# A change to a kernel

A Trainium2 kernel in Tile. Each change is traced through the code before it is run; then its result is given, and at the end why.

## The inputs

From the reference program:

~~~python
kernel_name = 'mk_adj_preln_d2_adj_512_32636e'
def setup_inputs(seed: int = 0):
    np.random.seed(seed)
    _w = jnp.asarray
    def _rec_inputs():
        import jax
        import jax.numpy as jnp
        _gk = jax.random.key(seed)
        x = 7.22e-05 + 1 * jax.random.normal(jax.random.fold_in(_gk, 1), (64, 256, 512), jnp.float32)
        _w = (1.0 + jnp.arange(256, dtype=jnp.float32)) ** -0.5
        _w = _w / _w.mean()
        _pij = jnp.clip(0.015625 * _w[:, None] * _w[None, :], 0.0, 1.0)
        _a = jax.random.uniform(jax.random.fold_in(_gk, 2), (256, 256)) < _pij
        _a = jnp.logical_or(_a, jnp.eye(256, dtype=bool))
        adj = _a.astype(jnp.int32)
        return x, adj
    x, adj = _rec_inputs()
    def _L0_gnn_setup():
        import jax, jax.numpy as jnp
        import numpy as np
        B, N, D = (8, 2048, 512)
        NEG_SLOPE = 0.2
        key = jax.random.key(seed)
        k1, k2, k3, k4, k5 = jax.random.split(key, 5)
        x = jax.random.normal(k1, (B, N, D), dtype=jnp.float32)
        adj = jax.random.randint(k2, (N, N), 0, 2, dtype=jnp.int32)
        adj = jnp.maximum(adj, jnp.eye(N, dtype=jnp.int32))
        W = jax.random.normal(k3, (D, D), dtype=jnp.float32) * (1.0 / np.sqrt(D))
        a_src = jax.random.normal(k4, (D,), dtype=jnp.float32) * (1.0 / np.sqrt(D))
        a_dst = jax.random.normal(k5, (D,), dtype=jnp.float32) * (1.0 / np.sqrt(D))
        return {'x': x, 'adj': adj, 'W': W, 'a_src': a_src, 'a_dst': a_dst}
    _L0_gnn_all = _L0_gnn_setup()
    _L0_gnn_in = {k: v for k, v in _L0_gnn_all.items() if k in ('W', 'a_src', 'a_dst', )}
    del _L0_gnn_all
    def _L1_gnn_setup():
        import jax, jax.numpy as jnp
        import numpy as np
        D_MODEL = 512
        NUM_HEADS = 8
        D_HEAD = D_MODEL // NUM_HEADS
        B, N = (4, 2048)
        key = jax.random.key(seed)
        ks = jax.random.split(key, 10)
        s = 1.0 / np.sqrt(D_MODEL)
        inp = {'h': jax.random.normal(ks[0], (B, N, D_MODEL), dtype=jnp.float32), 'adj': jax.random.randint(ks[1], (N, N), 0, 2, dtype=jnp.int32), 'Wq': jax.random.uniform(ks[2], (D_MODEL, D_MODEL), jnp.float32, -s, s), 'bq': jax.random.uniform(ks[3], (D_MODEL,), jnp.float32, -s, s), 'Wk': jax.random.uniform(ks[4], (D_MODEL, D_MODEL), jnp.float32, -s, s), 'bk': jax.random.uniform(ks[5], (D_MODEL,), jnp.float32, -s, s), 'Wv': jax.random.uniform(ks[6], (D_MODEL, D_MODEL), jnp.float32, -s, s), 'bv': jax.random.uniform(ks[7], (D_MODEL,), jnp.float32, -s, s), 'Wo': jax.random.uniform(ks[8], (D_MODEL, D_MODEL), jnp.float32, -s, s), 'bo': jax.random.uniform(ks[9], (D_MODEL,), jnp.float32, -s, s)}
        return inp
    _L1_gnn_all = _L1_gnn_setup()
    _L1_gnn_in = {k: v for k, v in _L1_gnn_all.items() if k in ('Wq', 'bq', 'Wk', 'bk', 'Wv', 'bv', 'Wo', 'bo', )}
    del _L1_gnn_all
    return {
        "x": x,
        "adj": adj,
        "L0_gnn_W": _L0_gnn_in["W"],
        "L0_gnn_a_src": _L0_gnn_in["a_src"],
        "L0_gnn_a_dst": _L0_gnn_in["a_dst"],
        "L1_gnn_Wq": _L1_gnn_in["Wq"],
        "L1_gnn_bq": _L1_gnn_in["bq"],
        "L1_gnn_Wk": _L1_gnn_in["Wk"],
        "L1_gnn_bk": _L1_gnn_in["bk"],
        "L1_gnn_Wv": _L1_gnn_in["Wv"],
        "L1_gnn_bv": _L1_gnn_in["bv"],
        "L1_gnn_Wo": _L1_gnn_in["Wo"],
        "L1_gnn_bo": _L1_gnn_in["bo"],
    }
~~~

## The kernel

This version passes the check below. Parts that the changes do not touch are left out, as marked.

~~~python
from contextlib import ExitStack
from functools import partial
import concourse.bass as bass
import concourse.tile as tile
from concourse import mybir
from concourse.masks import make_identity
from concourse._compat import with_exitstack
F32 = mybir.dt.float32
I32 = mybir.dt.int32
AF = mybir.ActivationFunctionType
ALU = mybir.AluOpType
AX = mybir.AxisListType
PSUM = bass.MemoryType.PSUM
P = 128
HEADS = 8
NEG_SLOPE = 0.2
EPS = 1e-5
MASKED = -3.0e38
FLOOR = -1.0e30
GB = 1
Q = 32
END = object()
# ... lines 23 to 40 left out
):
    nc = tc.nc
    B, N, D = x.shape
    NC = N // P
    DC = D // P
    NT = GB * NC
    TOK = NT * P
    G = B // GB
    DH = D // HEADS
    HD = D // 2
    SCALE = 1.0 / DH**0.5
    assert D == 512 and N == 256 and B % GB == 0 and DH == 64
    const = ctx.enter_context(tc.tile_pool(name="const", bufs=1))
    dram = ctx.enter_context(tc.tile_pool(name="dram", bufs=1, space=bass.MemoryType.DRAM))
    x_rows = x.rearrange("b n d -> (b n) d")
    out_rows = out.rearrange("b n d -> (b n) d")
    def load_row(t, src):
        nc.gpsimd.dma_start(t, bass.AP(tensor=src.tensor, offset=src.offset, ap=[[0, P], [1, D]]))
    def load_col(t, src):
        nc.gpsimd.dma_start(t, src.rearrange("(c p) -> p c", p=P))
    ident = const.tile([P, P], F32, tag="ident", name="ident")
    make_identity(nc, ident)
    ones = const.tile([P, P], F32, tag="ones", name="ones")
    nc.gpsimd.memset(ones, 1.0)
    half = const.tile([P, 2, Q], F32, tag="half", name="half")
# ... lines 66 to 68 left out
    minus_half = const.tile([P, NT], F32, tag="minus_half", name="minus_half")
    nc.gpsimd.memset(minus_half, -0.5)
    bo_b = const.tile([P, D], F32, tag="bo_b", name="bo_b")
    cols = {
        nm: const.tile([P, DC], F32, tag=f"{nm}_c", name=f"{nm}_c") for nm in ("bv", "bq", "bk")
    }
    def token_stats(mv, x_t, nm, small):
        st = small.tile([P, 6], F32, tag="st", name=f"st{nm}")
        nc.vector.bn_stats(st, x_t)
        nc.vector.bn_aggr(mv, st)
    def inverse_std(mv, nm, small):
        ve = small.tile([P, NT], F32, tag="ve", name=f"ve{nm}")
        nc.vector.tensor_scalar_add(ve, mv[:, :, 1], EPS)
        rstd = small.tile([P, NT], F32, tag="rstd", name=f"rstd{nm}")
        nc.gpsimd.tensor_tensor(rstd, ve, minus_half, op=ALU.pow)
        return rstd
    def norm_stats(xt, nm, small):
        mv = small.tile([P, NT, 2], F32, tag="mv", name=f"mv{nm}")
        for t in range(NT):
            token_stats(mv[:, t, :], xt[:, t, :], f"{nm}_{t}", small)
        return mv, inverse_std(mv, nm, small)
    def project_rows(dst, hT, w_t, t):
        for c in range(DC):
            nc.tensor.matmul(
                dst, hT[:, c, t * P : (t + 1) * P], w_t[:, c, :], start=(c == 0), stop=(c == DC - 1)
            )
    def project_T(dst, hT, w_t, e):
        for c in range(DC):
            nc.tensor.matmul(
                dst, w_t[:, c, e * P : (e + 1) * P], hT[:, c, :], start=(c == 0), stop=(c == DC - 1)
            )
    flag = const.tile([1, 1], I32, tag="flag", name="flag")
    def bounded():
        weights = ctx_b.enter_context(tc.tile_pool(name="weights", bufs=1))
        big = ctx_b.enter_context(tc.tile_pool(name="big", bufs=1))
        work = ctx_b.enter_context(tc.tile_pool(name="work", bufs=1))
        small = ctx_b.enter_context(tc.tile_pool(name="small", bufs=3))
        ps_mm = ctx_b.enter_context(tc.tile_pool(name="ps_mm", bufs=8, space=PSUM))
        def bank(shape, name):
            return ps_mm.tile(shape, F32, tag="mm", name=name)
        B11, B21, B22, T1, T2, T3, T4N = range(7)
        def load_w(src, name):
            t = weights.tile([P, DC, D], F32, tag=name, name=name)
            nc.sync.dma_start(t, src.rearrange("(c p) e -> p c e", p=P))
            return t
        def load_quarters(src, name):
            wt = weights.tile([P, 7, DC // 2, HD], F32, tag=name, name=name)
            for slot, i, j in ((B11, 0, 0), (B21, 1, 0), (B22, 1, 1), (T3, 0, 1)):
                nc.sync.dma_start(wt[:, slot, :, :], quarter_of(src, i, j))
            return wt
        def quarter_of(src, i, j):
            return src[i * HD : (i + 1) * HD, j * HD : (j + 1) * HD].rearrange(
                "(c p) e -> p c e", p=P
            )
        def combine_w(wt):
            nc.vector.tensor_sub(wt[:, T1], wt[:, T3], wt[:, B11])
            nc.vector.tensor_sub(wt[:, T2], wt[:, B22], wt[:, T1])
            nc.vector.tensor_sub(wt[:, T3], wt[:, B22], wt[:, T3])
            nc.vector.tensor_sub(wt[:, T4N], wt[:, B21], wt[:, T2])
        def combine(a, name):
            s = work.tile([P, 4, DC // 2, P], F32, tag=name[0], name="_".join(name))
            nc.vector.tensor_add(s[:, 0], a(1, 0), a(1, 1))
            nc.vector.tensor_sub(s[:, 1], s[:, 0], a(0, 0))
            nc.vector.tensor_sub(s[:, 2], a(0, 0), a(1, 0))
            nc.vector.tensor_sub(s[:, 3], a(0, 1), s[:, 1])
            return s
        def products(a, s, name, product, read):
            plan = (
                (a(0, 0), B11),
                (s[:, 1], T2),
                (a(0, 1), B21),
                (s[:, 2], T3),
                (s[:, 0], T1),
                (a(1, 1), T4N),
                (s[:, 3], B22),
            )
            for n, (left, slot) in enumerate(plan):
                ps = bank([P, D], f"{name}_{n}")
                product(ps, left, slot)
                read(n, ps)
                yield
        def add_up(n, ps, dst, s2):
            if n == 1:
                nc.vector.tensor_add(s2, dst(0, 0), ps)
# ... lines 153 to 161 left out
            elif n == 6:
                nc.vector.tensor_add(dst(0, 1), dst(0, 1), ps)
        def product_rows(wt, dst, left, slot):
            for c in range(2):
                nc.tensor.matmul(
                    dst[:, 0:HD], left[:, c, :], wt[:, slot, c, :], start=c == 0, stop=c == 1
                )
        def product_cols(wts, dst, left, slot):
            for n, wt in enumerate(wts):
                for e in range(2):
                    at = (2 * n + e) * P
                    for c in range(2):
                        nc.tensor.matmul(
                            dst[:, at : at + P], wt[:, slot, c, e * P : (e + 1) * P], left[:, c, :],
                            start=c == 0, stop=c == 1,
                        )
        xts = {}
        def load_group(g):
            xt = big.tile([P, NT, D], F32, tag="x", name=f"x_{g}", bufs=6)
            nc.sync.dma_start(
                xt, x_rows[g * TOK : (g + 1) * TOK, :].rearrange("(t p) d -> p t d", p=P)
            )
            xts[g] = xt
        load_group(0)
        w_sb = load_w(w, "w_sb")
        a_rows = [work.tile([P, D], F32, tag=f"aT{j}", name=f"a_row_{j}", bufs=2 - j) for j in range(2)]
        load_row(a_rows[0], a_src)
        load_row(a_rows[1], a_dst)
        adj_sb = work.tile([P, NC, N], I32, tag="e1", name="adj_sb", bufs=2)
        nc.gpsimd.dma_start(adj_sb, adj.rearrange("(c p) m -> p c m", p=P))
        load_group(1)
        wq_sb = load_quarters(wqT, "wq_sb")
        wk_sb = load_quarters(wkT, "wk_sb")
        load_group(2)
        wo_sb = load_w(woT, "wo_sb")
        wv_sb = load_quarters(wvT, "wv_sb")
        for nm, src in (("bv", bv), ("bq", bq), ("bk", bk)):
            load_col(cols[nm], src)
        load_row(bo_b, bo)
        wa = [weights.tile([P, D], F32, tag=f"wa_{j}", name=f"wa_{j}") for j in range(2)]
        maskT = weights.tile([P, NC, N], F32, tag="maskT", name="maskT")
        def node_weights():
            wa_c = weights.tile([P, 2, DC], F32, tag="wa_c", name="wa_c")
            for c in range(DC):
                for j in range(2):
                    junk = work.tile([P, D], F32, tag="junk", name=f"junk_a_{j}_{c}")
                    nc.vector.scalar_tensor_tensor(
                        junk, w_sb[:, c, :], 1.0, a_rows[j], op0=ALU.mult, op1=ALU.mult,
                        accum_out=wa_c[:, j, c : c + 1],
                    )
            for j in range(2):
                pa = bank([P, D], f"pwa_{j}")
                for c in range(DC):
                    nc.tensor.transpose(
                        pa[:, c * P : (c + 1) * P], wa_c[:, j, c : c + 1].to_broadcast([P, P]), ident
                    )
                (nc.vector.tensor_copy if j else nc.scalar.copy)(wa[j], pa)
        def edge_mask():
            adj_f = work.tile([P, NC, N], F32, tag="em", name="adj_f", bufs=2)
            nc.vector.tensor_scalar(adj_f, adj_sb, 0.0, None, op0=ALU.not_equal)
            pm = bank([P, NC, N], "pmask")
            for m in range(NC):
                for c in range(NC):
                    nc.tensor.transpose(
                        pm[:, m, c * P : (c + 1) * P], adj_f[:, c, m * P : (m + 1) * P], ident
                    )
            nc.scalar.copy(maskT, pm)
        bias0 = weights.tile([P, 4], F32, tag="bias0", name="bias0")
        bias10 = weights.tile([P, 4], F32, tag="bias10", name="bias10")
        def prepare_qk():
            for n, col in enumerate((cols["bq"], cols["bk"])):
                nc.vector.tensor_copy(bias0[:, 2 * n : 2 * n + 2], col[:, 0:2])
                nc.vector.tensor_sub(bias10[:, 2 * n : 2 * n + 2], col[:, 2:4], col[:, 0:2])
            combine_w(wq_sb)
            combine_w(wk_sb)
        def output_bias():
            pb = bank([P, D], "pbias")
            for c in range(DC):
                nc.tensor.matmul(
                    pb,
                    cols["bv"][:, c : c + 1].to_broadcast([P, P]),
                    wo_sb[:, c, :],
                    start=(c == 0),
                    stop=(c == DC - 1),
                )
            nc.vector.tensor_add(bo_b, pb, bo_b)
        def constants():
            def whole(wt, src, nm):
                b12 = work.tile([P, DC // 2, HD], F32, tag="b12", name=f"b12_{nm}", bufs=2)
                nc.gpsimd.dma_start(b12, quarter_of(src, 0, 1))
                return ((wt[:, B11], b12), (wt[:, B21], wt[:, B22]))
            ok = weights.tile([P, 2 * DC + 5], F32, tag="ok", name="ok")
            diag = weights.tile([P, P], F32, tag="diag", name="diag")
# ... lines 255 to 257 left out
            rows = weights.tile([P, 2 * DC], F32, tag="rows", name="rows")
            for n in range(2):
                w_q = whole((wq_sb, wk_sb)[n], (wqT, wkT)[n], "qk"[n])
                pgs = [bank([P, P], f"pgram_{n}_{e}") for e in range(DC)]
                for e in range(DC):
# ... lines 263 to 266 left out
                gms = [
                    work.tile([P, P], F32, tag="gram", name=f"gram_{n}_{e}", bufs=DC) for e in range(DC)
# ... lines 269 to 276 left out
                gms = [
                    work.tile([P, P], F32, tag="gram", name=f"gram2_{n}_{e}", bufs=DC)
# ... lines 279 to 287 left out
                for e in range(DC):
                    j = n * DC + e
                    ab = work.tile([P, P], F32, tag="gabs", name=f"gabs_{j}")
# ... lines 291 to 293 left out
            junk = work.tile([P, D], F32, tag="junk", name="junk_b")
            sq = weights.tile([P, 4], F32, tag="sq", name="sq")
# ... lines 296 to 300 left out
            for j, src in enumerate((bq, bk)):
                row = work.tile([1, D], F32, tag="b12", name=f"brow_{j}", bufs=2)
# ... lines 303 to 310 left out
            big_v = weights.tile([P, 1], F32, tag="big_v", name="big_v")
            wv_q = whole(wv_sb, wvT, "v")
            svs = weights.tile([P, 2 * DC], F32, tag="svs", name="svs")
            for c in range(DC):
                for j in range(2):
                    sqv = work.tile([P, HD], F32, tag="junk", name=f"sqv_{c}_{j}")
# ... lines 317 to 321 left out
                yield
            nc.vector.tensor_reduce(big_v, svs, AX.X, ALU.add)
            nc.vector.tensor_scalar(
                ok[:, 2 * DC + 4 : 2 * DC + 5], big_v, 1.0e8, None, op0=ALU.is_le
            )
            okm = weights.tile([P, 1], F32, tag="okm", name="okm")
            nc.vector.tensor_reduce(okm, ok, AX.X, ALU.min)
            yield
            pk = bank([1, 1], "pok")
            nc.tensor.matmul(pk, okm, ones[:, 0:1], start=True, stop=True)
            nc.vector.tensor_scalar(flag, pk, P - 0.5, None, op0=ALU.is_lt)
        nodes, edges, sums0, lefts, norms, qkv, vs, outs = {}, {}, {}, {}, {}, {}, {}, {}
        def normalize0(g):
            xt = xts[g]
            mv, rstd = norm_stats(xt, f"0_{g}", small)
            nmr = small.tile([P, NT], F32, tag="nmr", name=f"nmr_{g}")
            yield
            nc.vector.scalar_tensor_tensor(
                nmr, mv[:, :, 0], -1.0, rstd, op0=ALU.mult, op1=ALU.mult
            )
            h = big.tile([P, NT, D], F32, tag="h", name=f"h_{g}", bufs=2)
            es = small.tile([P, NT], F32, tag="es", name=f"es_{g}")
            ed = small.tile([P, NT], F32, tag="ed", name=f"ed_{g}")
            for t in range(NT):
                nc.scalar.activation(
                    h[:, t, :], xt[:, t, :], AF.Relu, bias=nmr[:, t : t + 1], scale=rstd[:, t : t + 1]
                )
            yield
            for t in range(NT):
                for dst, a in ((es, 0), (ed, 1)):
                    junk = work.tile([P, D], F32, tag="junk", name=f"junk_{g}_{t}")
                    nc.vector.scalar_tensor_tensor(
                        junk, h[:, t, :], 1.0, wa[a], op0=ALU.mult, op1=ALU.mult,
                        accum_out=dst[:, t : t + 1],
                    )
            edl = small.tile([P, NT], F32, tag="edl", name=f"edl_{g}")
            nc.vector.tensor_scalar_mul(edl, ed, NEG_SLOPE)
            nodes[g] = h, es, ed, edl
            yield
        def weights0(g):
# ... lines 362 to 367 left out
            e1 = work.tile([P, NC, N], F32, tag="e1", name=f"e1_{g}", bufs=2)
            e2 = work.tile([P, NC, N], F32, tag="e2", name=f"e2_{g}")
            for m in range(NC):
                nc.scalar.activation(e1[:, m, :], pe, AF.Exp, bias=ed[:, m : m + 1])
                nc.scalar.activation(
                    e2[:, m, :], pe, AF.Exp, bias=edl[:, m : m + 1], scale=NEG_SLOPE
                )
            yield
            nc.vector.tensor_max(e1, e1, e2)
            em = work.tile([P, NC, N], F32, tag="em", name=f"em_{g}", bufs=2)
            nc.vector.tensor_mul(em, e1, maskT)
            esum = work.tile([P, N], F32, tag="esum", name=f"esum_{g}")
            nc.vector.tensor_add(esum, em[:, 0, :], em[:, 1, :])
            edges[g] = em, esum
            yield
        def aggregate0(g):
            h = nodes.pop(g)[0]
            em, esum = edges.pop(g)
            uT = big.tile([P, DC, TOK], F32, tag="uT", name=f"uT_{g}")
            for dp in range(0, DC, 2):
                pu = bank([P, 2, N], f"pu_{g}_{dp}")
                for d in range(2):
                    for m in range(NC):
                        nc.tensor.matmul(
                            pu[:, d, :],
                            h[:, m, (dp + d) * P : (dp + d + 1) * P],
                            em[:, m, :],
                            start=(m == 0),
                            stop=(m == NC - 1),
                        )
                nc.scalar.copy(uT[:, dp : dp + 2, :], pu)
                yield
            rs = small.tile([P, NT], F32, tag="rs", name=f"rs_{g}")
            ps = bank([P, NT], f"ps_{g}")
            for t in range(NT):
                nc.tensor.matmul(
                    ps[:, t : t + 1], esum[:, t * P : (t + 1) * P], ones[:, 0:1], start=True, stop=True
                )
            yield
            nc.vector.tensor_scalar_max(rs, ps, 1e-38)
            nc.vector.reciprocal(rs, rs)
            sums0[g] = uT, rs
            yield
        def project_half(dst, left, w_t, t, n):
            for c in (2 * n, 2 * n + 1):
                nc.tensor.matmul(
                    dst, left(c, t), w_t[:, c, :], start=(c == 0), stop=(c == DC - 1)
                )
        def transform0(g):
            xt = xts[g]
            uT, rs = sums0.pop(g)
            def left(c, t):
                return uT[:, c, t * P : (t + 1) * P]
            for t in range(NT):
                po = bank([P, D], f"po0_{g}_{t}")
                project_half(po, left, w_sb, t, 0)
                yield
                project_half(po, left, w_sb, t, 1)
                nc.vector.scalar_tensor_tensor(
                    xt[:, t, :], po, rs[:, t : t + 1], xt[:, t, :], op0=ALU.mult, op1=ALU.add
                )
                yield
        def normalize1(g):
            xt = xts[g]
            mv = small.tile([P, NT, 2], F32, tag="mv", name=f"mv1_{g}")
            for t in range(NT):
                token_stats(mv[:, t, :], xt[:, t, :], f"1_{g}_{t}", small)
                if t == 0:
                    yield
            rstd = inverse_std(mv, f"1_{g}", small)
            yield
            nmr = small.tile([P, NT], F32, tag="nmr1", name=f"nmr1_{g}")
            nc.vector.scalar_tensor_tensor(
                nmr, mv[:, :, 0], -1.0, rstd, op0=ALU.mult, op1=ALU.mult
            )
            norms[g] = big.tile([P, NT, D], F32, tag="xn", name=f"xn_{g}")
            for t in range(NT):
                nc.scalar.activation(
                    norms[g][:, t, :], xt[:, t, :], AF.Identity,
                    bias=nmr[:, t : t + 1], scale=rstd[:, t : t + 1],
                )
            yield
        def transpose1(g):
            xn = norms.pop(g)
            hT = big.tile([P, DC, TOK], F32, tag="hT", name=f"hT_{g}")
            def a(t, j):
                return hT[:, 2 * j : 2 * j + 2, t * P : (t + 1) * P]
# ... lines 455 to 464 left out
        def project_qk(g):
            a, s = lefts[g]
            halves = [
                big.tile([P, 4, TOK], F32, tag=f"qk{j}", name=f"qk{j}_{g}")
                for j in range(2)
            ]
            s2 = work.tile([P, 4, P], F32, tag="s2", name=f"s2_{g}")
            def dst(i, j):
                return halves[j][:, :, i * P : (i + 1) * P]
            def read(n, ps):
                ps = ps.rearrange("p (c n) -> p c n", c=4)
                if n == 0:
                    for c in range(4):
                        nc.scalar.activation(
                            dst(0, 0)[:, c, :], ps[:, c, :], AF.Identity, bias=bias0[:, c : c + 1]
                        )
                elif n == 4:
                    p5 = work.tile([P, 4, P], F32, tag="p5", name=f"p5_{g}")
                    for c in range(4):
                        nc.scalar.activation(
                            p5[:, c, :], ps[:, c, :], AF.Identity, bias=bias10[:, c : c + 1]
                        )
                    ps = p5
                add_up(n, ps, dst, s2)
            qkv[g] = halves
            yield from products(a, s, f"pqk_{g}", partial(product_cols, (wq_sb, wk_sb)), read)
        def project_v(g):
            a, s = lefts.pop(g)
            v = [big.tile([P, NT, HD], F32, tag=f"v{j}", name=f"v{j}_{g}") for j in range(2)]
            s2 = work.tile([P, HD], F32, tag="s2v", name=f"s2v_{g}")
            vs[g] = v
            def dst(i, j):
                return v[j][:, i, :]
            def read(n, ps):
                if n == 0:
                    nc.scalar.copy(dst(0, 0), ps[:, 0:HD])
                add_up(n, ps[:, 0:HD], dst, s2)
            yield from products(a, s, f"pv_{g}", partial(product_rows, wv_sb), read)
        def attention(g):
# ... lines 504 to 506 left out
            def scores(e):
                ex = work.tile([P, 2, NC, N], F32, tag="ex", name=f"ex_{g}_{e}", bufs=2)
# ... lines 509 to 523 left out
            def masks(e, ex):
                for r in range(2):
                    nc.vector.tensor_mul(ex[:, r, :, :], ex[:, r, :, :], maskT)
                sm = work.tile([P, 2, N], F32, tag="sm", name=f"sm_{g}_{e}", bufs=4)
                nc.vector.tensor_add(sm, ex[:, :, 0, :], ex[:, :, 1, :])
                return sm
            def values(j, pair):
# ... lines 531 to 543 left out
                aT.append(work.tile([P, 2, N], F32, tag=f"aT{j}", name=f"aT{j}_{g}", bufs=2 - j))
# ... lines 545 to 564 left out
            rc = work.tile([P, N], F32, tag="rc", name=f"rc_{g}")
            nc.vector.reciprocal(rc, psm)
            rb = work.tile([P, DC, N], F32, tag="rb", name=f"rb_{g}")
            for e in range(DC):
                for r in range(2):
# ... lines 570 to 575 left out
                    )
            outs[g] = aT, rb
            yield
        def scale(g):
            aT, rb = outs.pop(g)
            for j in range(2):
                nc.vector.tensor_mul(aT[j], aT[j], rb[:, 2 * j : 2 * j + 2, :])
            outs[g] = aT
            yield
        def output(g):
            xt = xts.pop(g)
            aT = outs.pop(g)
            def left(c, t):
                return aT[c // 2][:, c % 2, t * P : (t + 1) * P]
            for t in range(NT):
                po = bank([P, D], f"po1_{g}_{t}")
                project_half(po, left, wo_sb, t, 0)
                yield
                project_half(po, left, wo_sb, t, 1)
                nc.vector.tensor_add(xt[:, t, :], po, xt[:, t, :])
                row = (g * NT + t) * P
                nc.sync.dma_start(out_rows[row : row + P, :], xt[:, t, :])
                yield
        def load(g):
            load_group(g)
            yield
        running = {}
        def step(stage, g):
            if 0 <= g < G:
                if (stage, g) not in running:
                    running[stage, g] = stage(g)
                next(running[stage, g])
        def steps(*todo):
            for stage, g in todo:
                step(stage, g)
        side = constants()
        def aside(n=1):
            for _ in range(n):
                next(side, END)
        K, V, W, O = (project_qk, 0), (project_v, 0), (transform0, 1), (output, -2)
        N0, E0, U0, N1, X1 = (
            (normalize0, 2), (weights0, 2), (aggregate0, 2), (normalize1, 1), (transpose1, 1)
        )
        A, A_OLD = (attention, 0), (attention, -1)
        second = [
            W, N1, E0, K, W, W, N1, A_OLD, A, N1, E0, A, V, A, V, V, V, V, U0, V, V,
            X1, U0, X1, U0, X1, U0, A, A, (scale, -1),
        ]
        period = [(load, 3), A_OLD, K, A_OLD, O, K, O, N0, K, O, N0, K, O, N0, K, W, K] + second
        last = [A_OLD, A_OLD, A_OLD, O, O, O, O, (scale, -1)]
        steps((normalize0, 0), (normalize0, 0))
        node_weights()
        edge_mask()
        steps((normalize0, 0), (weights0, 0))
        aside()
        steps((normalize0, 1), (weights0, 0), (aggregate0, 0), (aggregate0, 0))
        prepare_qk()
        steps((aggregate0, 0), (aggregate0, 0), (normalize0, 1), (transform0, 0), (transform0, 0))
        steps((normalize1, 0), (transform0, 0), (transform0, 0), (normalize1, 0))
        aside(2)
        step(normalize1, 0)
        aside()
        output_bias()
        steps((transpose1, 0), (transpose1, 0), (transpose1, 0))
        first = [
            (load, 3), K, (normalize0, 1), K, (weights0, 1), K, N0, K, (weights0, 1), N0, K,
            (aggregate0, 1), (aggregate0, 1), N0, K, (aggregate0, 1), (aggregate0, 1), W,
        ]
        for i in range(G + 2):
            for n, (stage, ahead) in enumerate(last if i == G else period if i else first + second):
                g = i + ahead
                if i == 0 and ahead == 1 and stage in (normalize0, weights0, aggregate0):
                    g = 1
                if i == 0 and n == len(first):
                    combine_w(wv_sb)
                step(stage, g)
                if i and n % 2:
                    aside()
        assert next(side, END) is END
        for gen in running.values():
            assert next(gen, END) is END
    def general():
        big = ctx_g.enter_context(tc.tile_pool(name="gbig", bufs=1))
        work = ctx_g.enter_context(tc.tile_pool(name="gwork", bufs=2))
        small = ctx_g.enter_context(tc.tile_pool(name="gsmall", bufs=2))
        ps_mm = ctx_g.enter_context(tc.tile_pool(name="gps_mm", bufs=2, space=PSUM))
        ps_tr = ctx_g.enter_context(tc.tile_pool(name="gps_tr", bufs=2, space=PSUM))
        ps_sc = ctx_g.enter_context(tc.tile_pool(name="gps_sc", bufs=2, space=PSUM))
        whole = {}
        for nm, src in (("w", w), ("wq", wqT), ("wk", wkT), ("wv", wvT), ("wo", woT)):
            whole[nm] = big.tile([P, DC, D], F32, tag=f"g{nm}", name=f"g{nm}")
            nc.sync.dma_start(whole[nm], src.rearrange("(c p) e -> p c e", p=P))
        adj_sb = big.tile([P, NC, N], I32, tag="gadj", name="gadj")
        nc.gpsimd.dma_start(adj_sb, adj.rearrange("(c p) m -> p c m", p=P))
        bqs_c = big.tile([P, DC], F32, tag="gbqs", name="gbqs")
        nc.vector.tensor_scalar_mul(bqs_c, cols["bq"], SCALE)
        a_src_b = big.tile([P, D], F32, tag="a_src_b", name="a_src_b")
        a_dst_b = big.tile([P, D], F32, tag="a_dst_b", name="a_dst_b")
        for t, src in ((a_src_b, a_src), (a_dst_b, a_dst)):
# ... lines 675 to 677 left out
        mbias = big.tile([P, NC, N], F32, tag="mbias", name="mbias")
        nc.vector.tensor_scalar(mbias, adj_sb, 0.0, MASKED, op0=ALU.is_equal, op1=ALU.mult)
        def normed_T(xt, nm):
            mv, rstd = norm_stats(xt, nm, small)
            hT = big.tile([P, DC, TOK], F32, tag="ghT", name=f"ghT{nm}")
            for t in range(NT):
                xn = work.tile([P, D], F32, tag="gxn", name=f"gxn{nm}_{t}")
# ... lines 685 to 688 left out
                pt = ps_tr.tile([P, DC, P], F32, tag="gtr", name=f"gpt{nm}_{t}")
# ... lines 690 to 693 left out
        def numerators(z, nm, floor):
            nmx = small.tile([P, 1], F32, tag="gnmx", name=f"gnmx{nm}")
            nc.vector.tensor_reduce(nmx, z, AX.X, ALU.max)
            nc.vector.tensor_scalar(nmx, nmx, FLOOR, -1.0, op0=ALU.max, op1=ALU.mult)
            pr = work.tile([P, N], F32, tag="gpr", name=f"gpr{nm}")
            sm = small.tile([P, 1], F32, tag="gsm", name=f"gsm{nm}")
# ... lines 700 to 702 left out
            rc = small.tile([P, 1], F32, tag="grc", name=f"grc{nm}")
            nc.vector.reciprocal(rc, sm)
            pp = ps_tr.tile([P, NC, P], F32, tag="gtr", name=f"gpp{nm}")
            for m in range(NC):
                nc.tensor.transpose(pp[:, m, :], pr[:, m * P : (m + 1) * P], ident)
            pT = work.tile([P, NC, P], F32, tag="gpT", name=f"gpT{nm}")
            nc.vector.tensor_copy(pT, pp)
            return pT, rc
        with tc.For_i(0, G * TOK, TOK) as at:
            xt = big.tile([P, NT, D], F32, tag="gx", name="gx")
# ... lines 713 to 716 left out
            wh = big.tile([P, NT, D], F32, tag="gwh", name="gwh")
            es = small.tile([P, NT], F32, tag="ges", name="ges")
            ed = small.tile([P, NT], F32, tag="ged", name="ged")
            for t in range(NT):
                pw = ps_mm.tile([P, D], F32, tag="gmm", name=f"gpw_{t}")
                project_rows(pw, hT, whole["w"], t)
                nc.scalar.copy(wh[:, t, :], pw)
                for dst, a in ((ed, a_dst_b), (es, a_src_b)):
                    junk = work.tile([P, D], F32, tag="gjunk", name=f"gjunk_{t}")
# ... lines 726 to 729 left out
            for b in range(GB):
                per = ps_tr.tile([P, N], F32, tag="gtr", name=f"gper_{b}")
# ... lines 732 to 736 left out
                for c in range(NC):
                    t = b * NC + c
                    z = work.tile([P, N], F32, tag="gz", name=f"gz_{t}")
# ... lines 740 to 744 left out
                    po = ps_mm.tile([P, D], F32, tag="gmm", name=f"gpo0_{t}")
# ... lines 746 to 753 left out
            qT = big.tile([P, DC, TOK], F32, tag="gqT", name="gqT")
            kT = big.tile([P, DC, TOK], F32, tag="gkT", name="gkT")
            v = big.tile([P, NT, D], F32, tag="gv", name="gv")
            for e in range(DC):
                pq = ps_mm.tile([P, TOK], F32, tag="gmm", name=f"gpq_{e}")
# ... lines 759 to 762 left out
                pk = ps_mm.tile([P, TOK], F32, tag="gmm", name=f"gpk_{e}")
                project_T(pk, hT, whole["wk"], e)
                nc.vector.tensor_scalar_add(kT[:, e, :], pk, cols["bk"][:, e : e + 1])
            for t in range(NT):
                pv = ps_mm.tile([P, D], F32, tag="gmm", name=f"gpv_{t}")
                project_rows(pv, hT, whole["wv"], t)
                nc.scalar.copy(v[:, t, :], pv)
            for t in range(NT):
                b, c = divmod(t, NC)
                nc.vector.tensor_add(xt[:, t, :], xt[:, t, :], bo_b)
                av = work.tile([P, D], F32, tag="gav", name=f"gav_{t}")
                for h in range(HEADS):
                    e, r = divmod(h, 2)
                    rows = slice(r * DH, (r + 1) * DH)
                    psc = ps_sc.tile([P, N], F32, tag="gsc", name=f"gpsc_{t}_{h}")
# ... lines 778 to 784 left out
                    z = work.tile([P, N], F32, tag="gz", name=f"gz1_{t}_{h}")
                    nc.vector.tensor_add(z, psc, mbias[:, c, :])
                    pT, rc = numerators(z, f"1_{t}_{h}", None)
                    pav = ps_sc.tile([P, DH], F32, tag="gav", name=f"gpav_{t}_{h}")
# ... lines 789 to 797 left out
                pa = ps_tr.tile([P, DC, P], F32, tag="gtr", name=f"gpa_{t}")
                for c in range(DC):
                    nc.tensor.transpose(pa[:, c, :], av[:, c * P : (c + 1) * P], ident)
                aT = work.tile([P, DC, P], F32, tag="gaT", name=f"gaT_{t}")
                nc.scalar.copy(aT, pa)
                po = ps_mm.tile([P, D], F32, tag="gmm", name=f"gpo1_{t}")
                project_rows(po, aT, whole["wo"], 0)
                nc.vector.tensor_add(xt[:, t, :], po, xt[:, t, :])
            nc.sync.dma_start(
                out_rows[bass.ds(at, TOK), :].rearrange("(t p) d -> p t d", p=P), xt
            )
    with ExitStack() as ctx_b:
        engines = {
            mybir.EngineType.PE, mybir.EngineType.DVE, mybir.EngineType.Activation,
            mybir.EngineType.SP,
        }
        with tc.manual_schedule(engines=engines):
            bounded()
    flag_dram = dram.tile([1, 1], I32, tag="flag_dram", name="flag_dram")
    nc.sync.dma_start(flag_dram, flag)
    unproven = nc.values_load(flag_dram[0:1, 0:1], min_val=0, max_val=1)
    with tc.If(unproven > 0):
        with ExitStack() as ctx_g:
            general()
_INS = [
# ... lines 823 to 825 left out
_TRANSPOSED = {"L1_gnn_Wq", "L1_gnn_Wk", "L1_gnn_Wv", "L1_gnn_Wo"}
def kernel(**inputs):
# ... lines 828 to 834 left out
    for name in _INS:
# ... lines 836 to 838 left out
        args.append(nc.dram_tensor(f"in_{name}_dram", a.shape, _mybir.dt.from_np(a.dtype), kind="ExternalInput").ap())
    shape = _np.asarray(inputs["x"]).shape
    args.append(nc.dram_tensor("out_0_dram", shape, _mybir.dt.float32, kind="ExternalOutput").ap())
# ... lines 842 to 846 left out
~~~

## The check

Each version is built for the chip and then run in the instruction-level simulator with its race detector on. The run must end, and the outputs must be finite and agree with the reference within bounds. A version can fail by a data race, a semaphore race, a deadlock, NaN or inf, wrong values, a read of memory that it has not written, or a refusal by the build. The simulator fills memory that was never written with NaN and refuses most reads of bytes that still belong to an earlier tile. Tile gives a tile its slot at its first write; tiles of one tag take their slots in the order in which the code first writes them, while other ready work may be reordered; a deadlock over slots is found when the kernel is built.

## Change 1, to the kernel above

~~~diff
--- before.py
+++ after.py
@@ -76,9 +76,9 @@
         st = small.tile([P, 6], F32, tag="st", name=f"st{nm}")
         nc.vector.bn_stats(st, x_t)
         nc.vector.bn_aggr(mv, st)
-    def inverse_std(mv, nm, small):
+    def inverse_std(var, nm, small, scale=1.0):
         ve = small.tile([P, NT], F32, tag="ve", name=f"ve{nm}")
-        nc.vector.tensor_scalar_add(ve, mv[:, :, 1], EPS)
+        nc.vector.tensor_scalar(ve, var, scale, EPS, op0=ALU.mult, op1=ALU.add)
         rstd = small.tile([P, NT], F32, tag="rstd", name=f"rstd{nm}")
         nc.gpsimd.tensor_tensor(rstd, ve, minus_half, op=ALU.pow)
         return rstd
@@ -86,7 +86,7 @@
         mv = small.tile([P, NT, 2], F32, tag="mv", name=f"mv{nm}")
         for t in range(NT):
             token_stats(mv[:, t, :], xt[:, t, :], f"{nm}_{t}", small)
-        return mv, inverse_std(mv, nm, small)
+        return mv, inverse_std(mv[:, :, 1], nm, small)
     def project_rows(dst, hT, w_t, t):
         for c in range(DC):
             nc.tensor.matmul(
@@ -107,10 +107,6 @@
         def bank(shape, name):
             return ps_mm.tile(shape, F32, tag="mm", name=name)
         B11, B21, B22, T1, T2, T3, T4N = range(7)
-        def load_w(src, name):
-            t = weights.tile([P, DC, D], F32, tag=name, name=name)
-            nc.sync.dma_start(t, src.rearrange("(c p) e -> p c e", p=P))
-            return t
         def load_quarters(src, name):
             wt = weights.tile([P, 7, DC // 2, HD], F32, tag=name, name=name)
             for slot, i, j in ((B11, 0, 0), (B21, 1, 0), (B22, 1, 1), (T3, 0, 1)):
@@ -127,10 +123,10 @@
             nc.vector.tensor_sub(wt[:, T4N], wt[:, B21], wt[:, T2])
         def combine(a, name):
             s = work.tile([P, 4, DC // 2, P], F32, tag=name[0], name="_".join(name))
-            nc.vector.tensor_add(s[:, 0], a(1, 0), a(1, 1))
-            nc.vector.tensor_sub(s[:, 1], s[:, 0], a(0, 0))
-            nc.vector.tensor_sub(s[:, 2], a(0, 0), a(1, 0))
-            nc.vector.tensor_sub(s[:, 3], a(0, 1), s[:, 1])
+            nc.gpsimd.tensor_tensor(s[:, 0], a(1, 0), a(1, 1), op=ALU.add)
+            nc.gpsimd.tensor_tensor(s[:, 1], s[:, 0], a(0, 0), op=ALU.subtract)
+            nc.gpsimd.tensor_tensor(s[:, 2], a(0, 0), a(1, 0), op=ALU.subtract)
+            nc.gpsimd.tensor_tensor(s[:, 3], a(0, 1), s[:, 1], op=ALU.subtract)
             return s
         def products(a, s, name, product, read):
             plan = (
@@ -183,17 +179,20 @@
             )
             xts[g] = xt
         load_group(0)
-        w_sb = load_w(w, "w_sb")
+        w_c = [big.tile([P, 2, D], F32, tag=tag, name=f"w_{tag}") for tag in ("hT", "xn")]
+        for i in range(2):
+            nc.sync.dma_start(w_c[i], w[i * HD : (i + 1) * HD, :].rearrange("(c p) e -> p c e", p=P))
         a_rows = [work.tile([P, D], F32, tag=f"aT{j}", name=f"a_row_{j}", bufs=2 - j) for j in range(2)]
         load_row(a_rows[0], a_src)
         load_row(a_rows[1], a_dst)
         adj_sb = work.tile([P, NC, N], I32, tag="e1", name="adj_sb", bufs=2)
         nc.gpsimd.dma_start(adj_sb, adj.rearrange("(c p) m -> p c m", p=P))
         load_group(1)
+        w_sb = load_quarters(w, "w_sb")
         wq_sb = load_quarters(wqT, "wq_sb")
         wk_sb = load_quarters(wkT, "wk_sb")
         load_group(2)
-        wo_sb = load_w(woT, "wo_sb")
+        wo_sb = load_quarters(woT, "wo_sb")
         wv_sb = load_quarters(wvT, "wv_sb")
         for nm, src in (("bv", bv), ("bq", bq), ("bk", bk)):
             load_col(cols[nm], src)
@@ -206,7 +205,7 @@
                 for j in range(2):
                     junk = work.tile([P, D], F32, tag="junk", name=f"junk_a_{j}_{c}")
                     nc.vector.scalar_tensor_tensor(
-                        junk, w_sb[:, c, :], 1.0, a_rows[j], op0=ALU.mult, op1=ALU.mult,
+                        junk, w_c[c // 2][:, c % 2, :], 1.0, a_rows[j], op0=ALU.mult, op1=ALU.mult,
                         accum_out=wa_c[:, j, c : c + 1],
                     )
             for j in range(2):
@@ -234,22 +233,24 @@
                 nc.vector.tensor_sub(bias10[:, 2 * n : 2 * n + 2], col[:, 2:4], col[:, 0:2])
             combine_w(wq_sb)
             combine_w(wk_sb)
+        def whole(wt, src, nm):
+            b12 = work.tile([P, DC // 2, HD], F32, tag="b12", name=f"b12_{nm}", bufs=2)
+            nc.gpsimd.dma_start(b12, quarter_of(src, 0, 1))
+            return ((wt[:, B11], b12), (wt[:, B21], wt[:, B22]))
         def output_bias():
+            wo_q = whole(wo_sb, woT, "o")
             pb = bank([P, D], "pbias")
-            for c in range(DC):
-                nc.tensor.matmul(
-                    pb,
-                    cols["bv"][:, c : c + 1].to_broadcast([P, P]),
-                    wo_sb[:, c, :],
-                    start=(c == 0),
-                    stop=(c == DC - 1),
-                )
+            for j in range(2):
+                for c in range(DC):
+                    nc.tensor.matmul(
+                        pb[:, j * HD : (j + 1) * HD],
+                        cols["bv"][:, c : c + 1].to_broadcast([P, P]),
+                        wo_q[c // 2][j][:, c % 2, :],
+                        start=(c == 0),
+                        stop=(c == DC - 1),
+                    )
             nc.vector.tensor_add(bo_b, pb, bo_b)
         def constants():
-            def whole(wt, src, nm):
-                b12 = work.tile([P, DC // 2, HD], F32, tag="b12", name=f"b12_{nm}", bufs=2)
-                nc.gpsimd.dma_start(b12, quarter_of(src, 0, 1))
-                return ((wt[:, B11], b12), (wt[:, B21], wt[:, B22]))
             ok = weights.tile([P, 2 * DC + 5], F32, tag="ok", name="ok")
             diag = weights.tile([P, P], F32, tag="diag", name="diag")
             nc.vector.memset(diag, 0.0)
@@ -326,22 +327,34 @@
             )
             okm = weights.tile([P, 1], F32, tag="okm", name="okm")
             nc.vector.tensor_reduce(okm, ok, AX.X, ALU.min)
-            yield
+            for _ in range(12):
+                yield
             pk = bank([1, 1], "pok")
             nc.tensor.matmul(pk, okm, ones[:, 0:1], start=True, stop=True)
             nc.vector.tensor_scalar(flag, pk, P - 0.5, None, op0=ALU.is_lt)
         nodes, edges, sums0, lefts, norms, qkv, vs, outs = {}, {}, {}, {}, {}, {}, {}, {}
         def normalize0(g):
             xt = xts[g]
-            mv, rstd = norm_stats(xt, f"0_{g}", small)
-            nmr = small.tile([P, NT], F32, tag="nmr", name=f"nmr_{g}")
-            yield
-            nc.vector.scalar_tensor_tensor(
-                nmr, mv[:, :, 0], -1.0, rstd, op0=ALU.mult, op1=ALU.mult
-            )
             h = big.tile([P, NT, D], F32, tag="h", name=f"h_{g}", bufs=2)
             es = small.tile([P, NT], F32, tag="es", name=f"es_{g}")
             ed = small.tile([P, NT], F32, tag="ed", name=f"ed_{g}")
+            nmean = small.tile([P, NT], F32, tag="nmean", name=f"nmean_{g}")
+            ssq = small.tile([P, NT], F32, tag="ssq", name=f"ssq_{g}")
+            for t in range(NT):
+                nc.scalar.activation(
+                    h[:, t, :], xt[:, t, :], AF.Copy, accum_out=nmean[:, t : t + 1]
+                )
+            nc.vector.tensor_scalar_mul(nmean, nmean, -1.0 / D)
+            yield
+            for t in range(NT):
+                nc.scalar.activation(
+                    h[:, t, :], xt[:, t, :], AF.Square, bias=nmean[:, t : t + 1],
+                    accum_out=ssq[:, t : t + 1],
+                )
+            rstd = inverse_std(ssq, f"0_{g}", small, 1.0 / D)
+            yield
+            nmr = small.tile([P, NT], F32, tag="nmr", name=f"nmr_{g}")
+            nc.vector.tensor_mul(nmr, nmean, rstd)
             for t in range(NT):
                 nc.scalar.activation(
                     h[:, t, :], xt[:, t, :], AF.Relu, bias=nmr[:, t : t + 1], scale=rstd[:, t : t + 1]
@@ -375,9 +388,9 @@
             yield
             nc.vector.tensor_max(e1, e1, e2)
             em = work.tile([P, NC, N], F32, tag="em", name=f"em_{g}", bufs=2)
-            nc.vector.tensor_mul(em, e1, maskT)
+            nc.gpsimd.tensor_tensor(em, e1, maskT, op=ALU.mult)
             esum = work.tile([P, N], F32, tag="esum", name=f"esum_{g}")
-            nc.vector.tensor_add(esum, em[:, 0, :], em[:, 1, :])
+            nc.gpsimd.tensor_tensor(esum, em[:, 0, :], em[:, 1, :], op=ALU.add)
             edges[g] = em, esum
             yield
         def aggregate0(g):
@@ -406,27 +419,29 @@
             yield
             nc.vector.tensor_scalar_max(rs, ps, 1e-38)
             nc.vector.reciprocal(rs, rs)
-            sums0[g] = uT, rs
-            yield
-        def project_half(dst, left, w_t, t, n):
-            for c in (2 * n, 2 * n + 1):
-                nc.tensor.matmul(
-                    dst, left(c, t), w_t[:, c, :], start=(c == 0), stop=(c == DC - 1)
-                )
+            def a(t, j):
+                return uT[:, 2 * j : 2 * j + 2, t * P : (t + 1) * P]
+            sums0[g] = a, combine(a, ("us", str(g))), rs
+            yield
+        def spread(ps, shape):
+            return ps[:, 0:HD].unsqueeze(1).to_broadcast(shape)
         def transform0(g):
-            xt = xts[g]
-            uT, rs = sums0.pop(g)
-            def left(c, t):
-                return uT[:, c, t * P : (t + 1) * P]
-            for t in range(NT):
-                po = bank([P, D], f"po0_{g}_{t}")
-                project_half(po, left, w_sb, t, 0)
-                yield
-                project_half(po, left, w_sb, t, 1)
+            a, s, rs = sums0.pop(g)
+            xt = xts[g].rearrange("p t (j d) -> p t j d", j=2)
+            def add(i, j, ps):
+                dst = xt[:, i, :, :] if j is None else xt[:, i, j, :]
+                src = spread(ps, [P, 2, HD]) if j is None else ps[:, 0:HD]
                 nc.vector.scalar_tensor_tensor(
-                    xt[:, t, :], po, rs[:, t : t + 1], xt[:, t, :], op0=ALU.mult, op1=ALU.add
-                )
-                yield
+                    dst, src, rs[:, i : i + 1], dst, op0=ALU.mult, op1=ALU.add
+                )
+            where = (
+                ((0, None), (1, None)), ((1, None), (0, 1)), ((0, 0),), ((1, None),), ((1, 1), (0, 1)),
+                ((1, 0),), ((0, 1),),
+            )
+            def read(n, ps):
+                for i, j in where[n]:
+                    add(i, j, ps)
+            yield from products(a, s, f"po0_{g}", partial(product_rows, w_sb), read)
         def normalize1(g):
             xt = xts[g]
             mv = small.tile([P, NT, 2], F32, tag="mv", name=f"mv1_{g}")
@@ -434,7 +449,7 @@
                 token_stats(mv[:, t, :], xt[:, t, :], f"1_{g}_{t}", small)
                 if t == 0:
                     yield
-            rstd = inverse_std(mv, f"1_{g}", small)
+            rstd = inverse_std(mv[:, :, 1], f"1_{g}", small)
             yield
             nmr = small.tile([P, NT], F32, tag="nmr1", name=f"nmr1_{g}")
             nc.vector.scalar_tensor_tensor(
@@ -580,22 +595,27 @@
             aT, rb = outs.pop(g)
             for j in range(2):
                 nc.vector.tensor_mul(aT[j], aT[j], rb[:, 2 * j : 2 * j + 2, :])
-            outs[g] = aT
+            def a(t, j):
+                return aT[j][:, :, t * P : (t + 1) * P]
+            outs[g] = a, combine(a, ("as", str(g)))
             yield
         def output(g):
             xt = xts.pop(g)
-            aT = outs.pop(g)
-            def left(c, t):
-                return aT[c // 2][:, c % 2, t * P : (t + 1) * P]
-            for t in range(NT):
-                po = bank([P, D], f"po1_{g}_{t}")
-                project_half(po, left, wo_sb, t, 0)
-                yield
-                project_half(po, left, wo_sb, t, 1)
-                nc.vector.tensor_add(xt[:, t, :], po, xt[:, t, :])
+            a, s = outs.pop(g)
+            quarters = xt.rearrange("p t (j d) -> p (t j) d", j=2)
+            where = (
+                quarters, quarters[:, 1:4, :], quarters[:, 0:1, :], quarters[:, 2:4, :],
+                quarters[:, 1:4:2, :], quarters[:, 2:3, :], quarters[:, 1:2, :],
+            )
+            def store(t):
                 row = (g * NT + t) * P
                 nc.sync.dma_start(out_rows[row : row + P, :], xt[:, t, :])
-                yield
+            def read(n, ps):
+                dst = where[n]
+                nc.vector.tensor_add(dst, spread(ps, [P, dst.shape[1], HD]), dst)
+                if n >= 5:
+                    store(6 - n)
+            yield from products(a, s, f"po1_{g}", partial(product_rows, wo_sb), read)
         def load(g):
             load_group(g)
             yield
@@ -618,28 +638,33 @@
         )
         A, A_OLD = (attention, 0), (attention, -1)
         second = [
-            W, N1, E0, K, W, W, N1, A_OLD, A, N1, E0, A, V, A, V, V, V, V, U0, V, V,
-            X1, U0, X1, U0, X1, U0, A, A, (scale, -1),
+            E0, K, O, A_OLD, A, E0, W, W, W, V, W, W, V, W, W, N1, N1, V, N1, A, V, A,
+            U0, V, V, U0, V, X1, X1, X1, U0, U0, A, A, (scale, -1),
         ]
-        period = [(load, 3), A_OLD, K, A_OLD, O, K, O, N0, K, O, N0, K, O, N0, K, W, K] + second
-        last = [A_OLD, A_OLD, A_OLD, O, O, O, O, (scale, -1)]
-        steps((normalize0, 0), (normalize0, 0))
+        period = [
+            (load, 3), A_OLD, K, A_OLD, O, K, N0, O, K, N0, O, K, N0, O, K, O, N0, K, O,
+        ] + second
+        last = [A_OLD, A_OLD, A_OLD, O, O, O, O, O, O, O, (scale, -1)]
+        steps((normalize0, 0), (normalize0, 0), (normalize0, 0))
         node_weights()
         edge_mask()
         steps((normalize0, 0), (weights0, 0))
         aside()
-        steps((normalize0, 1), (weights0, 0), (aggregate0, 0), (aggregate0, 0))
+        steps((normalize0, 1), (weights0, 0), (normalize0, 1), (aggregate0, 0), (aggregate0, 0))
+        combine_w(w_sb)
+        steps((aggregate0, 0), (aggregate0, 0), (normalize0, 1))
+        steps((transform0, 0), (transform0, 0), (transform0, 0))
         prepare_qk()
-        steps((aggregate0, 0), (aggregate0, 0), (normalize0, 1), (transform0, 0), (transform0, 0))
-        steps((normalize1, 0), (transform0, 0), (transform0, 0), (normalize1, 0))
+        steps((transform0, 0), (transform0, 0), (transform0, 0), (transform0, 0))
+        steps((normalize1, 0), (normalize1, 0))
         aside(2)
         step(normalize1, 0)
         aside()
         output_bias()
         steps((transpose1, 0), (transpose1, 0), (transpose1, 0))
         first = [
-            (load, 3), K, (normalize0, 1), K, (weights0, 1), K, N0, K, (weights0, 1), N0, K,
-            (aggregate0, 1), (aggregate0, 1), N0, K, (aggregate0, 1), (aggregate0, 1), W,
+            (load, 3), K, (normalize0, 1), K, (weights0, 1), K, N0, K, (weights0, 1), N0, K, N0,
+            (aggregate0, 1), (aggregate0, 1), N0, K, (aggregate0, 1), (aggregate0, 1),
         ]
         for i in range(G + 2):
             for n, (stage, ahead) in enumerate(last if i == G else period if i else first + second):
@@ -809,7 +834,7 @@
     with ExitStack() as ctx_b:
         engines = {
             mybir.EngineType.PE, mybir.EngineType.DVE, mybir.EngineType.Activation,
-            mybir.EngineType.SP,
+            mybir.EngineType.SP, mybir.EngineType.Pool,
         }
         with tc.manual_schedule(engines=engines):
             bounded()
~~~

### Trace

1. The diff, hunk by hunk.
 - `inverse_std` takes a variance AP and a scale. `norm_stats` passes `mv[:, :, 1]`.
 - `load_w` goes. `combine` moves from the vector engine to gpsimd.
 - `w_c` takes two 4 KiB tiles in `big` tags `hT` and `xn`. `w_sb` and `wo_sb` become seven-slot quarter tiles.
 - `node_weights` reads `w_c`. `whole` moves out of `constants`. `output_bias` uses `whole(wo_sb, woT, "o")` and tag `b12`.
 - `constants` yields 12 times before `pok`.
 - `normalize0` takes its statistics from accumulating activations, with tags `nmean` and `ssq`.
 - `em` and `esum` move to gpsimd.
 - `aggregate0` ends in `combine` under tag `us`. `transform0` and `output` use `products`. `scale` combines under tag `as`.
 - The step lists change, `combine_w(w_sb)` is added, and Pool joins the manual schedule.

2. `inverse_std`: does the first phase still get variance plus EPS? `ssq` holds the sum of (x - mean)^2, because the activation computes func(in*scale+bias) with bias `nmean`. Scale 1/D and EPS follow. `nmr = nmean * rstd` equals -mean*rstd. `nmean` is written by the Copy accumulation, then multiplied by -1/512 before Square reads it. This closes.

3. `combine` on gpsimd: all operands are `hT`, `uT`, `aT` and `s`, which are SBUF tiles, so no PSUM operand reaches Pool. `em` reads `e1` and `maskT`, and `esum` reads `em`, also in SBUF. The Trainium skill (GPSIMD Engine Reference) warns that consecutive Pool instructions are no barrier between cores. Here each partition reads only its own core's partitions, and Tile tracks `s[:, 0]` into `s[:, 1]`.

4. `w_c`: are its chunks right? `w[i*256:(i+1)*256, :]` in two chunks of 128 gives chunk c at `w_c[c // 2][:, c % 2, :]`. Shape [128, 2, 512] is 4096 bytes, equal to `hT` [128, 4, 256] and `xn` [128, 2, 512]. The last reader is `node_weights`, issued before `normalize1` and `transpose1` write those tags for group 0. This closes.

5. Space, from the printed tiles.
 - Weights: 5*14336 + 4096 + 2048 + 512 plus small ones, about 78.6 KB.
 - Big: 24576 + 8192 + 3*4096 + 8192 + 4096 = 57344.
 - Work: about 65024, with `us`, `as` and one transpose combine at 4096 each.
 - Const and small: about 4.6 KB.
 The sum is near 205.5 KB against about 212,800 bytes, so some 7 KB remains. The left-out lines may hold more tiles, so this does not refuse the kernel on the printed code.

6. Does the new `transform0` sum rebuild the product? The seven products are A11·B11, S2·T2, A12·B21, S3·T3, S1·T1, A22·T4N and S4·B22. The required sums are:
 - C11 = p0+p2
 - C12 = p0+p1+p4+p6
 - C21 = p0+p1+p3+p5
 - C22 = p0+p1+p3+p4
 `where` gives p0 to all four, p1 to row 1 and C12, p2 to C11, p3 to row 1, p4 to C22 and C12, p5 to C21, p6 to C12. These match, and `rs[:, i : i + 1]` scales by the destination row. `output` uses quarter indices 2t+j: `1:4` for p1, `2:4` for p3, `1:4:2` for p4. These match as well.

7. Step counts.
 - `transform0` yields 7; group 0 gets 3+4, and `second` has W seven times.
 - `normalize0` yields 4; group 0 gets 3+1, group 1 gets 1+1+1 and one in `first`, and the period has four N0.
 - K is 6+1, V is 7, U0 is 4, O is 6+1, and `last` has seven O.
 The generators end where the final assert expects. `hT` is free by X1, since all seven V come before it. `us` is rewritten only in the fourth U0, after the seven W.

8. Could the tags deadlock? O's sixth product reads `aT[1]` before the third A_OLD in `second`. In `last`, three A_OLD come before the seven O, so the `aT1` slot depends on attention lines that are left out. The printed lines do not settle that case.

9. Who writes each slot of the quarter tiles? `load_quarters` loads only `(B11, 0, 0), (B21, 1, 0), (B22, 1, 1), (T3, 0, 1)`. Slots T1, T2 and T4N come from `combine_w`, which also turns T3 from B12 into B22-B12.
 - `wq_sb` and `wk_sb`: `prepare_qk`.
 - `w_sb`: the new `combine_w(w_sb)`, before the first `transform0`.
 - `wv_sb`: `combine_w(wv_sb)` at `n == len(first)`, before the first V.
 - `wo_sb`: is there a call? `output_bias` runs `whole(wo_sb, woT, "o")`, which loads only `b12` and reads B11, B21 and B22. The diff adds no `combine_w(wo_sb)`. Before the change `wo_sb` was a plain [128, 4, 512] tile, so no unchanged line had cause to combine it.

10. Follow it. At i = 2, `(output, -2)` starts group 0 with `partial(product_rows, wo_sb)`. Product 0 reads B11, which is loaded. Product 1 is `(s[:, 1], T2)`, so `wt[:, slot, c, :]` reads slot 4 of `wo_sb`, 2048 bytes per partition that no instruction writes. `weights` is opened first in `bounded` and `wo_sb` keeps its own tag with bufs=1, so no earlier tile used those bytes and they still hold the NaN fill. The matmul puts NaN in PSUM, and `read(1, ps)` adds it to `quarters[:, 1:4, :]`, which `store` sends to `out`. Products 4 (T1) and 5 (T4N) do the same, and product 3 uses plain B12 in T3.

11. Is it rescued by `general`? That runs only if `flag` says unproven. `flag` comes from the bound checks in `constants`, whose printed lines never touch `wo_sb`'s T slots. The matmul on T2 runs in `bounded` either way.

12. Weighing: the missing combination of `wo_sb` is met on every schedule, in the first group's second output product. The possible slot cycle in `last` rests on unprinted lines and ranks below it. The bytes are fresh memory inside a partly written tile, not another tile's bytes, so the fault should show as NaN on the way to the output; a direct report of an unwritten read is the nearest alternative.

Verdict before the run: it produces NaN or inf (chance of passing: 3 in 100).

### Result

The version read memory that it had not written, or went out of bounds.

~~~text
RuntimeError: Attempt to read data for sbuf tensor wo_sb_126 (id: 26) accessed memory that's uninitialized
~~~

## Trying a fix

Steps 9 and 10 found this fault. The message's `wo_sb_126` (id: 26) is the quarter tile `wo_sb`, whose slots T1, T2 and T4N nobody fills. A repair must run `combine_w(wo_sb)` before the first `output`; beside `combine_w(wv_sb)` it keeps the seven-slot scheme.

~~~diff
--- before.py
+++ after.py
@@ -674,4 +674,5 @@
                 if i == 0 and n == len(first):
                     combine_w(wv_sb)
+                    combine_w(wo_sb)
                 step(stage, g)
                 if i and n % 2:
~~~

The call fills T1, T2 and T4N and turns T3 into B22-B12 at i = 0, while `output` first runs at i = 2. `output_bias` reads only B11, B21, B22 and its own `b12`, which the call leaves alone. No tile and no yield is added, and the failing version already built. The risk is a hidden race or wrong values later in `output`, which the products' sums in step 6 make unlikely. Chance of passing: 92 in 100.

The patched version passed the check.

The run confirms the cause and shows no second fault in the simulator; the patched version was not run on a chip. The patch cures: it writes the slots that `output` reads and keeps the quarter scheme whole. It puts four more subtractions on the vector engine at i = 0, though `output` first needs them at i = 2. The end of `output_bias` is another place for the call.

## Why change 1 failed

The rule comes from the check's text: a version can fail by a read of memory that it has not written. Before the change one DMA in `load_w` wrote the whole of `wo_sb`, so every slice that `output` read had been loaded.

A chip would be harmed too (not run). Product 3 would use plain B12, and products 1, 4 and 5 whatever SBUF held, all summed into `out`.

The trace in hindsight. The cause was right; the predicted form of failure was not. Step 9 decided it: "The diff adds no `combine_w(wo_sb)`", with step 10 following it to slot 4.

False: step 10, "The matmul puts NaN in PSUM", step 12, "the fault should show as NaN on the way to the output", and the verdict that follows from them. The run stopped with a RuntimeError at a read of uninitialized bytes, so no NaN was reported. Step 12 did name the direct report as the nearest alternative.

Steps 5 and 8 rested in part on left-out lines. The patch adds no tile and leaves the step lists alone, and the patched version passed the check, so the space doubt and the possible slot cycle in `last` are settled for the check.

To carry over. When a weight tile changes from a whole load to a layout whose extra slots are derived, find for each such tile the call that fills every slot the new reader indexes, before its first read. Here four of the five quarter tiles had their `combine_w` and one did not.
